# A change to a kernel

A Trainium2 kernel in raw Bass. Each change is traced through the code before it is run; then its result is given, and at the end why.

## The inputs

From the reference program:

~~~python
kernel_name = 'mk_gnn_resnorm_d4_gnn_r8_16e9f8'
~~~

The reference program's inputs, by name, type and shape:

~~~text
x: float32 [6250, 256]
src: int32 [100000]
dst: int32 [100000]
edge_attr3_1x1: float32 [100000, 1, 1]
edge_weight: float32 [100000]
L0_gnn_W1: float32 [256, 256]
L0_gnn_att_src1: float32 [4, 64]
L0_gnn_att_dst1: float32 [4, 64]
L0_gnn_b1: float32 [256]
L0_gnn_W2: float32 [256, 256]
L0_gnn_att_src2: float32 [4, 64]
L0_gnn_att_dst2: float32 [4, 64]
L0_gnn_b2: float32 [256]
L1_gnn_W1_rel: float32 [256, 256]
L1_gnn_b1: float32 [256]
L1_gnn_W1_root: float32 [256, 256]
L1_gnn_W2_rel: float32 [256, 256]
L1_gnn_b2: float32 [256]
L1_gnn_W2_root: float32 [256, 256]
L1_gnn_W3_rel: float32 [256, 256]
L1_gnn_b3: float32 [256]
L1_gnn_W3_root: float32 [256, 256]
L2_gnn_w1: float32 [256, 256]
L2_gnn_gamma1: float32 [256]
L2_gnn_beta1: float32 [256]
L2_gnn_w2: float32 [256, 256]
L2_gnn_eps_weight: float32 [1]
L2_gnn_gamma_h: float32 [256]
L2_gnn_beta_h: float32 [256]
L3_gnn_W: float32 [256, 256]
L3_gnn_w_att_src: float32 [1, 4, 64]
L3_gnn_w_att_dst: float32 [1, 4, 64]
~~~

## The kernel

This version passes the check below. Parts that the changes do not touch are left out, as marked.

~~~python
from contextlib import ExitStack
import concourse.bass as bass
from concourse import mybir
P = 128
N = 6250
E = 100000
D = 256
H = 4
C = D // H
NT = -(-N // P)
NTP = NT + NT % 2
NP = NTP * P
SP_, SC = 125, 800
U = 8
SLOTS = 4
BY_GATHER = 2
FAR = 2.0 ** 100
NCH = -(-(E // P + 1 + NT) // (U * SLOTS)) * U * SLOTS
EP = NCH * P
RUN = NCH // 32
RL = RUN * P
LOW, HIGH = 128, NT
RW = 4
MSG_ONE = D
MSG_P = D + 1
MSG_M = D + 1 + H
MSGW = D + 1 + 2 * H
NEG = -1.0e30
NO_NODE = -1.0
SLOPE = 0.2
EPS = 1e-5
ALU = mybir.AluOpType
ACT = mybir.ActivationFunctionType
AX = mybir.AxisListType
F32 = mybir.dt.float32
BF16 = mybir.dt.bfloat16
U16 = mybir.dt.uint16
I32 = mybir.dt.int32
assert E == SP_ * SC and NCH % (U * SLOTS) == 0 and NCH * P >= E + NT * (P - 1)
class Steps:
    def __init__(self, eng, sem):
        self.eng, self.sem, self.n = eng, sem, 0
    def __call__(self, ins):
        ins.then_inc(self.sem, 1)
        self.n += 1
        self.eng.wait_ge(self.sem, self.n)
def repeat_inner(ap, n):
    return ap.unsqueeze(2).to_broadcast([ap.shape[0], ap.shape[1], n])
def by_chunk(heads):
    return heads[:].rearrange("p h c -> p c h")
def pipeline(eng, *parts, slots=2):
    lags = [lag for _, lag in parts]
    peel = -(-(max(lags) + slots) // slots) * slots
    def step(n, r):
        for body, lag in parts:
            if not isinstance(n, int):
                body(n - lag if lag else n, (r - lag) % slots, False)
            elif 0 <= n - lag < NTP:
                body(n - lag, (n - lag) % slots, n - lag < slots)
    for n in range(peel):
        step(n, n % slots)
# ... lines 62 to 64 left out
    for n in range(NTP // slots * slots, NTP + max(lags)):
        step(n, n % slots)
def before(t, n):
    return isinstance(t, int) and t < n
def repeat_outer(ap, n):
    return ap.unsqueeze(1).to_broadcast([ap.shape[0], n, ap.shape[1]])
class Mem:
    def __init__(self, nc, ctx, phase):
        self.nc, self.ctx, self.phase, self.sems = nc, ctx, phase, []
    def sb(self, name, shape, dt=F32):
        return self.ctx.enter_context(self.nc.sbuf_tensor(f"{self.phase}_{name}", shape, dt))
    def ps(self, name, shape, dt=F32):
        return self.ctx.enter_context(self.nc.psum_tensor(f"{self.phase}_{name}", shape, dt))
    def sem(self, name):
        if not self.sems:
            self.ctx.callback(self.clear)
        self.sems.append(self.nc.alloc_semaphore(f"{self.phase}_{name}"))
        return self.sems[-1]
    def clear(self):
        self.nc.clear_and_free_semaphores(self.sems)
        self.nc.all_engine_barrier()
def setup_phase(nc, k, src, dst, ew, dist, x, table_x):
    with ExitStack() as ctx:
# ... lines 88 to 91 left out
        after = m.sb("after", [P, SC], I32)
        falls = m.sb("falls", [P, SC])
        fall = m.sb("fall", [P, 1])
        fall_ps = m.ps("fall_ps", [P, 512])
        const_all, fall_made, fall_summed = m.sem("const_all"), m.sem("fall_made"), m.sem("fall_summed")
        edges_in = m.sem("edges_in")
# ... lines 98 to 119 left out
        def _(pool):
            st = Steps(pool, const)
            pool.iota(k.chunk_no[:], [[P * P, NQ]], base=0, channel_multiplier=P,
                      allow_small_or_imprecise_dtypes=True)
            pool.iota(k.iota[:], [[1, P]], base=0, channel_multiplier=0,
                      allow_small_or_imprecise_dtypes=True)
            st(pool.memset(k.ident[:], 0.0))
            st(pool.affine_select(out=k.ident[:], in_=k.ident[:], compare_op=ALU.not_equal, fill=1.0,
                                  base=0, pattern=[[-1, P]], channel_multiplier=1))
            pool.iota(k.partition[:], [[0, 1]], base=0, channel_multiplier=1,
                      allow_small_or_imprecise_dtypes=True)
            st(pool.memset(k.before[:], 1.0))
            st(pool.affine_select(out=k.before[:], in_=k.before[:], compare_op=ALU.is_ge, fill=0.0,
                                  base=-1, pattern=[[1, P]], channel_multiplier=-1))
            pool.memset(k.ones[:], 1.0).then_inc(const_all, 1)
# ... lines 135 to 149 left out
        def _(pe):
            pe.wait_ge(const_all, 1)
            pe.wait_ge(fall_made, 1)
            pe.matmul(fall_ps[0:1, 0:1], fall[0:SP_], k.ones[0:SP_, 0:1], start=True, stop=True).then_inc(fall_summed, 1)
NQ = NCH // P + 1
def tiles_of_chunks(dve, st, k, ends, chunk_at):
    st(dve.tensor_tensor(chunk_at[:], repeat_inner(k.chunk_no[:], NT), repeat_outer(ends[:, 0:NT], NQ), ALU.is_ge))
    st(dve.tensor_reduce(k.tile_of[:], chunk_at[:], AX.X, ALU.add))
    st(dve.tensor_scalar(k.tile_of[:], k.tile_of[:], float(NT - 1), None, op0=ALU.min))
    for n, step in enumerate((MSGW, 3 * 2 * H)):
        st(dve.tensor_scalar(chunk_at[:, :, 0], k.tile_of[:], float(step), None, op0=ALU.mult))
        st(dve.tensor_copy(k.tile_off_i[:, n, :], chunk_at[:, :, 0]))
def place_sorted_phase(nc, k, rec_in, rec_to):
    with ExitStack() as ctx:
# ... lines 164 to 182 left out
        valid = m.sb("valid", [P, NQ, P])
        total_ps = m.ps("total_ps", [P, 512])
        dv, counted, masked = m.sem("dve"), m.sem("counted"), m.sem("masked")
        zero_made, rec_stored, totals_made, totals_summed = (
# ... lines 187 to 190 left out
        S = slice(0, SP_)
        nf, rest = NCH // P, NCH % P
        @block.sync
        def _(sp):
            sp.dma_start(rec_in[0:E].rearrange("(p s) w -> p (s w)", p=SP_),
                         k.rec[S].rearrange("p a b -> p (a b)")).then_inc(rec_stored, 16)
            sp.wait_ge(zero_made, 1)
            sp.dma_start(rec_in[E:E + P], zero[:]).then_inc(rec_stored, 16)
            sp.wait_ge(struck, 2)
            by_rows = rec_to.rearrange("(c e) w -> c (e w)", e=P)
            sp.dma_start(by_rows[0:nf * P].rearrange("(q p) x -> p q x", p=P),
                         rec[:, 0:nf].rearrange("p q e w -> p q (e w)")).then_inc(stored, 16)
            sp.dma_start(by_rows[nf * P:NCH], rec[0:rest, nf].rearrange("p e w -> p (e w)")).then_inc(stored, 16)
            sp.wait_ge(stored, 32)
        @block.gpsimd
        def _(pool):
            pool.wait_ge(rec_stored, 32)
            pool.wait_ge(off_made, 1)
            for q in range(NQ):
                pool.indirect_dma_start(
                    out=rec[:, q].rearrange("p e w -> p (e w)"), out_offset=None, in_=rec_in,
                    in_offset=bass.IndirectOffsetOnAxis(ap=off_i[:, q:q + 1], axis=0)).then_inc(rec_loaded, 16)
        @block.tensor
        def _(pe):
            pe.wait_ge(totals_made, 1)
            pe.matmul(total_ps[:, 0:NT], k.ones[S, :], totals[S, :], start=True, stop=True).then_inc(totals_summed, 1)
        @block.vector
        def _(dve):
# ... lines 219 to 224 left out
            def find(t, s):
                dve.tensor_scalar(mask[S, s], key[S], k.iota[S, bass.ds(t, 1)], None, op0=ALU.is_equal).then_inc(masked, 1)
            def count(t, s):
                dve.wait_ge(masked, t + 1)
                dve.tensor_reduce(totals[S, bass.ds(t, 1)], mask[S, s], AX.X, ALU.add).then_inc(counted, 1)
# ... lines 230 to 254 left out
            st(dve.tensor_tensor(shift[:], shift[:], size[:], ALU.add))
            st(dve.tensor_tensor(chunk_at[:], repeat_inner(k.tile_of[:], NT), repeat_outer(k.iota[:, 0:NT], NQ), ALU.is_equal))
            for of_tile, of_chunk in ((shift, off), (real_end, left)):
                st(dve.tensor_tensor(picked[:], chunk_at[:], repeat_outer(of_tile[:], NQ), ALU.mult))
                st(dve.tensor_reduce(of_chunk[:], picked[:], AX.X, ALU.add))
            st(dve.tensor_tensor(off[:], off[:], k.chunk_no[:], ALU.add))
# ... lines 261 to 264 left out
            for rows, qs in ((slice(0, P), slice(0, nf)), (slice(0, rest), slice(nf, NQ))):
                n = qs.stop - qs.start
                here = rec[rows, qs]
                st(dve.tensor_tensor(valid[rows, qs], repeat_outer(k.iota[rows, :], n), repeat_inner(left[rows, qs], P), ALU.is_lt))
                st(dve.tensor_scalar(here[:, :, :, 1], here[:, :, :, 1], -NO_NODE, None, op0=ALU.add))
                for w in range(RW):
# ... lines 271 to 279 left out
        def _(sp):
            for n in range(2):
                sp.dma_start(tile_dram[n, 0:nf * P].rearrange("(q p) -> p q", p=P), k.tile_off_i[:, n, 0:nf],
                             allow_slow_non_contiguous=True).then_inc(stored, 16)
                sp.dma_start(tile_dram[n, nf * P:NCH].rearrange("(p q) -> p q", q=1),
                             k.tile_off_i[0:NCH - nf * P, n, nf:nf + 1]).then_inc(stored, 16)
            sp.wait_ge(stored, 64)
            for n, row in enumerate((k.tile_off, k.tile_off_a)):
                sp.dma_start(row[0:1, :], tile_dram[n:n + 1, :]).then_inc(stored, 16)
            sp.wait_ge(stored, 96)
def sort_phase(nc, k, name, buckets, high, rec_to):
    CB = 8
    with ExitStack() as ctx:
# ... lines 293 to 310 left out
        before_ps = m.ps("before_ps", [P, 512])
        total_ps = m.ps("total_ps", [P, 512])
        dv = m.sem(f"dve")
        in_loop = m.sem(f"bucket_steps")
# ... lines 315 to 322 left out
        S = slice(0, SP_)
        @block.sync
        def _(sp):
            if high:
                sp.wait_ge(pads_made, 1)
                sp.dma_start(rec_to.rearrange("(p q) w -> p (q w)", p=P),
                             pads[:].rearrange("p a b -> p (a b)")).then_inc(pads_stored, 16)
        @block.vector
        def _(dve):
# ... lines 332 to 336 left out
            if high:
                st(dve.tensor_scalar(pos[S], key_i[S], 7, None, op0=ALU.arith_shift_right))
            else:
                st(dve.tensor_scalar(pos[S], key_i[S], LOW - 1, None, op0=ALU.bitwise_and))
            st(dve.tensor_copy(key[S], pos[S]))
# ... lines 342 to 344 left out
            with dve.Fori(0, buckets) as b:
                dve.tensor_scalar(mask[S], key[S], k.iota[S, bass.ds(b, 1)], None,
                                  op0=ALU.is_equal).then_inc(in_loop, 1)
                dve.wait_ge(in_loop, b * 4 + 1)
# ... lines 349 to 368 left out
            with dve.Fori(0, buckets) as b:
                dve.tensor_scalar(count[S], key[S], k.iota[S, bass.ds(b, 1)], base[S, bass.ds(b, 1)],
                                  op0=ALU.is_equal, op1=ALU.mult).then_inc(in_loop2, 1)
                dve.wait_ge(in_loop2, b * 2 + 1)
# ... lines 373 to 377 left out
        def _(pe):
            pe.wait_ge(totals_made, 1)
            pe.matmul(before_ps[:, 0:buckets], k.before[S, :], totals[S, 0:buckets], start=True, stop=True)
            pe.matmul(total_ps[:, 0:buckets], k.ones[S, :], totals[S, 0:buckets], start=True,
                      stop=True).then_inc(base_ps_made, 1)
        @block.scalar
        def _(act):
            def fill(s, at):
                act.copy(pos_ring[S, s, :], pos[S, bass.ds(at, CB)])
                act.copy(rec_ring[S, s].rearrange("p a b -> p (a b)"),
                         k.rec[S].rearrange("p a b -> p (a b)")[:, bass.ds(at * RW, CB * RW)]).then_inc(ring_full, 1)
            act.wait_ge(pos_made, 1)
            for s in range(2):
                fill(s, s * CB)
            with act.Fori(1, SC // CB // 2) as i:
                for s in range(2):
                    act.wait_ge(scattered[s], i * (16 * CB))
                    fill(s, (i * 2 + s) * CB)
# ... lines 396 to 414 left out
            def _(sp):
                sp.dma_start(k.rec[0:SP_].rearrange("p a b -> p (a b)"),
                             rec_to.rearrange("(p s) w -> p (s w)", p=SP_)).then_inc(loaded, 16)
                sp.wait_ge(loaded, 16)
def edges_phase(nc, k, rec_hi, rec_rows, flags_dram):
    with ExitStack() as ctx:
# ... lines 421 to 429 left out
        row = m.sb("row", [1, 3, P])
        tp = [m.ps(f"tp{n}", [P, P]) for n in range(2)]
        rows_ps = m.ps("rows_ps", [P, 512])
        rec_ps = [m.ps(f"rec_ps{n}", [P, RW, P]) for n in range(2)]
        loaded, dv, stored = m.sem("loaded"), m.sem("dve"), m.sem("stored")
        rec_turned, rec_made = m.sem("rec_turned"), m.sem("rec_made")
# ... lines 436 to 443 left out
        def _(sp):
            by_rows = rec_hi.rearrange("(c e) w -> c (e w)", e=P)
            sp.dma_start(rec_rows[:, 0:nf].rearrange("p q e w -> p q (e w)"),
                         by_rows[0:nf * P].rearrange("(q p) x -> p q x", p=P)).then_inc(loaded, 16)
            sp.dma_start(rec_rows[0:rest, nf].rearrange("p e w -> p (e w)"), by_rows[nf * P:NCH]).then_inc(loaded, 16)
            sp.wait_ge(breaks_made, 1)
            sp.dma_start(flags_dram, breaks[:]).then_inc(stored, 16)
            sp.wait_ge(stored, 16)
        @block.vector
        def _(dve):
# ... lines 454 to 457 left out
            dve.wait_ge(rec_made, len(columns))
            dve.tensor_copy(dst4[:], repeat_outer(rec[:, 1, :], H)).then_inc(dst4_made, 1)
            st(dve.tensor_copy(k.src[:], rec[:, 0, :]))
            st(dve.tensor_scalar(low_i[:], k.src[:], 7, None, op0=ALU.arith_shift_right))
# ... lines 462 to 522 left out
def codes_phase(nc, k, rec, codes_dram):
    nf, rest = NCH // P, NCH % P
    with ExitStack() as ctx:
        m = Mem(nc, ctx, "codes")
        ints = m.sb("ints", [P, 2, nf + 1, P], I32)
        low = m.sb("low", [P, 2, nf + 1, P], I32)
        none = m.sb("none", [P, nf + 1, P])
        codes = m.sb("codes", [P, 3, nf + 1, P], BF16)
        dv, made, stored = m.sem("dve"), m.sem("made"), m.sem("stored")
        block = ctx.enter_context(nc.Block())
        @block.sync
        def _(sp):
            sp.wait_ge(made, 1)
            for n in range(3):
                row = codes_dram[n].rearrange("(c e) -> c e", e=P)
                sp.dma_start(row[0:nf * P].rearrange("(q p) e -> p q e", p=P), codes[:, n, 0:nf]).then_inc(stored, 16)
                sp.dma_start(row[nf * P:NCH], codes[0:rest, n, nf]).then_inc(stored, 16)
            sp.wait_ge(stored, 96)
        @block.vector
        def _(dve):
            st = Steps(dve, dv)
            for rows, qs in ((slice(0, P), slice(0, nf)), (slice(0, rest), slice(nf, nf + 1))):
                at = (rows, qs)
                st(dve.tensor_scalar(none[at], rec[rows, qs, :, 1], 0.0, float(8 * P), op0=ALU.is_lt, op1=ALU.mult))
                for n in range(2):
                    st(dve.tensor_scalar(rec[rows, qs, :, n], rec[rows, qs, :, n], 0.0, None, op0=ALU.max))
                    st(dve.tensor_copy(ints[rows, n, qs], rec[rows, qs, :, n]))
                    st(dve.tensor_scalar(low[rows, n, qs], ints[rows, n, qs], P - 1, None, op0=ALU.bitwise_and))
                st(dve.tensor_tensor(codes[rows, 0, qs], low[rows, 1, qs], none[at], ALU.add))
                st(dve.tensor_copy(codes[rows, 1, qs], low[rows, 0, qs]))
                st(dve.tensor_scalar(ints[rows, 0, qs], ints[rows, 0, qs], 7, None, op0=ALU.arith_shift_right))
                st(dve.tensor_copy(codes[rows, 2, qs], ints[rows, 0, qs]))
            dve.sem_inc(made, 1)
class Ring:
    def __init__(self, m):
        self.messages = m.sb("messages", [P, SLOTS, U, MSGW])
        self.index = m.sb("index", [P, SLOTS, U], I32)
        self.gathered = [m.sem(f"gathered{s}") for s in range(SLOTS)]
    def gather(self, pool, table, s):
        for j in range(U):
            pool.indirect_dma_start(
                out=self.messages[:, s, j, 0:D], out_offset=None, in_=table,
                in_offset=bass.IndirectOffsetOnAxis(ap=self.index[:, s, j:j + 1], axis=0),
            ).then_inc(self.gathered[s], 16)
def aggregate_phase(nc, k, name, table, acc, scale, head_scale, softmax, width, started=None):
    with ExitStack() as ctx:
        m = Mem(nc, ctx, name)
        slots = started or Ring(m)
        ring, index, gathered = slots.messages, slots.index, slots.gathered
        member = m.sb("member", [P, 2, U, P])
        sums = [m.ps(f"sums{j}", [P, 512]) for j in range(U)]
        turn = m.sem("gather_turn")
        index_ready = m.sem("index_ready")
        set_up = m.sem("set_up")
        prepared = m.sem("prepared")
        member_made = m.sem("member_made")
        chunk_summed = m.sem("chunk_summed")
        chunk_added = m.sem("chunk_added")
        half_cleared = m.sem("half_cleared")
        block = ctx.enter_context(nc.Block())
        half = NTP * MSGW // 2
        assert head_scale == (started is not None)
        units = NCH // U
        @block.gpsimd
        def _(pool):
            if started:
                pool.memset(acc[:, half:], 0.0).then_inc(half_cleared, 1)
            with pool.Fori(1 if started else 0, units // SLOTS) as i:
                for s in range(SLOTS):
                    pool.wait_ge(index_ready, i * SLOTS + s + 1)
                    pool.sem_inc(turn, 1)
                    slots.gather(pool, table, s)
        @block.scalar
        def _(act):
            def fill(s, u, index_too):
                if softmax:
                    ins = act.copy(ring[:, s, :, MSG_P:MSG_P + H],
                                   by_chunk(k.numer)[:, bass.ds(u * U, U), :])
                if width > MSG_M:
                    ins = act.copy(ring[:, s, :, MSG_M:MSG_M + H],
                                   by_chunk(k.first_max)[:, bass.ds(u * U, U), :])
                if index_too:
                    ins = act.copy(index[:, s, :], k.src[:, bass.ds(u * U, U)])
                ins.then_inc(index_ready, 1)
            act.wait_ge(set_up, 1)
            for s in range(SLOTS):
                fill(s, s, not started)
            with act.Fori(1, units // SLOTS) as i:
                for s in range(SLOTS):
                    act.wait_ge(chunk_summed, i * (SLOTS * U) + (s + 1 - SLOTS) * U)
                    fill(s, i * SLOTS + s, True)
        @block.vector
        def _(dve):
            def begin(i, s):
                u = i * SLOTS + s
                dve.wait_ge(index_ready, u + 1)
                dve.tensor_tensor(member[:, s % 2], repeat_outer(k.iota[:], U),
                                  repeat_inner(k.local[:, bass.ds(u * U, U)], P), ALU.is_equal).then_inc(member_made, 1)
            def take(i, s):
                dve.wait_ge(gathered[s], i * (16 * U) + 16 * U)
                msgs = ring[:, s, :, 0:D]
                if scale is None:
                    dve.sem_inc(prepared, 1)
                elif head_scale:
                    heads = msgs.rearrange("p j (h f) -> p j h f", h=H)
                    weights = by_chunk(scale)[:, bass.ds((i * SLOTS + s) * U, U), :]
                    dve.tensor_tensor(heads, heads, weights.unsqueeze(3).to_broadcast([P, U, H, C]),
                                      ALU.mult).then_inc(prepared, 1)
                else:
                    u = i * SLOTS + s
                    dve.tensor_tensor(msgs, msgs, repeat_inner(scale[:, bass.ds(u * U, U)], D),
                                      ALU.mult).then_inc(prepared, 1)
            def add(i, s):
                u = i * SLOTS + s
                offs = nc.values_load_multi_w_load_instructions(
                    k.tile_off[0:1, bass.ds(u * U, U)], engines=(mybir.EngineType.DVE,),
                    min_val=0, max_val=(NT - 1) * MSGW, skip_runtime_bounds_check_because="made so")[1]
                for j in range(U):
                    dve.wait_ge(chunk_summed, u * U + (j + 1))
                    dve.wait_ge(chunk_added, u * U + (j + 1))
                    at = acc[:, bass.ds(offs[j], width)]
                    dve.tensor_tensor(at, at, sums[j][:, 0:width], ALU.add).then_inc(chunk_added, 1)
            dve.memset(ring[:, :, :, MSG_ONE], 1.0).then_inc(set_up, 1)
            begin(0, 0)
            if started:
                take(0, 0)
                dve.memset(acc[:, 0:half], 0.0).then_inc(chunk_added, 1)
                dve.wait_ge(half_cleared, 1)
            else:
                dve.memset(acc, 0.0).then_inc(chunk_added, 1)
                take(0, 0)
            with dve.Fori(0, units // SLOTS - 1) as i:
                for s in range(SLOTS):
                    following = (i + (s + 1) // SLOTS, (s + 1) % SLOTS)
                    begin(*following)
                    take(*following)
                    add(i, s)
            last = units // SLOTS - 1
            for s in range(SLOTS):
                following = (last, s + 1) if s + 1 < SLOTS else None
                if following:
                    begin(*following)
                    take(*following)
                add(last, s)
        @block.tensor
        def _(pe):
            def sum_unit(i, s, first):
                u = i * SLOTS + s
                pe.wait_ge(member_made, u + 1)
                pe.wait_ge(prepared, u + 1)
                for j in range(U):
                    if not first:
                        pe.wait_ge(chunk_added, u * U + (j + 2 - U))
                    pe.matmul(sums[j][:, 0:width], member[:, s % 2, j, :], ring[:, s, j, 0:width],
                              start=True, stop=True).then_inc(chunk_summed, 1)
            for s in range(SLOTS):
                sum_unit(0, s, s == 0)
            with pe.Fori(1, units // SLOTS) as i:
                for s in range(SLOTS):
                    sum_unit(i, s, False)
def project_phase(nc, k, name, table_in, w, att_src, att_dst, table_h):
    WE = D + 2 * H
    with ExitStack() as ctx:
        m = Mem(nc, ctx, name)
        w_sb = m.sb("w", [P, 2, WE])
        att = m.sb("att", [P, 2, D])
        prod = m.sb("prod", [P, 2, D])
        xin = m.sb("xin", [P, 4, D])
        xt = m.sb("xt", [P, 2, D])
        h_out = m.sb("h_out", [P, 4, D])
        xt_ps = [m.ps(f"xt_ps{s}", [P, 512]) for s in range(2)]
        h_ps = [m.ps(f"h_ps{s}", [P, 512]) for s in range(2)]
        w_in, dv = m.sem("w_in"), m.sem("dve")
        w_ready = m.sem("w_ready")
        loaded = [m.sem(f"loaded{s}") for s in range(4)]
        stored = [m.sem(f"stored{s}") for s in range(4)]
        turned, xt_made, summed, h_made = m.sem("turned"), m.sem("xt_made"), m.sem("summed"), m.sem("h_made")
        block = ctx.enter_context(nc.Block())
        @block.sync
        def _(sp):
            for c in range(2):
                sp.dma_start(w_sb[:, c, 0:D], w[c * P:(c + 1) * P, :]).then_inc(w_in, 16)
            for n, a in enumerate((att_src, att_dst)):
                flat = a.rearrange("h c -> (h c)") if len(a.shape) == 2 else a.rearrange("a h c -> (a h c)")
                sp.dma_start(att[:, n, :], flat.partition_broadcast(P)).then_inc(w_in, 16)
            def load(t, s, first):
                if not first:
                    sp.wait_ge(turned, t - 3)
                sp.dma_start(xin[:, s, :], table_in[bass.ds(t * P, P), :]).then_inc(loaded[s], 16)
            pipeline(sp, (load, 0), slots=4)
        @block.tensor
        def _(pe):
            pe.wait_ge(w_ready, 1)
            def turn(t, s, first):
                pe.wait_ge(loaded[s], (t - s) * 4 + 16)
                if not before(t, 2):
                    pe.wait_ge(xt_made, t - 1)
                for c in range(2):
                    ins = pe.transpose(xt_ps[s % 2][:, c * P:(c + 1) * P], xin[:, s, c * P:(c + 1) * P], k.ident[:])
                ins.then_inc(turned, 1)
            def multiply(t, s, first):
                pe.wait_ge(xt_made, t + 1)
                if not before(t, 2):
                    pe.wait_ge(h_made, t - 1)
                for c in range(2):
                    ins = pe.matmul(h_ps[s % 2][:, 0:WE], xt[:, s % 2, c * P:(c + 1) * P], w_sb[:, c, :],
                                    start=(c == 0), stop=(c == 1))
                ins.then_inc(summed, 1)
            pipeline(pe, (turn, 0), (multiply, 1), slots=4)
        @block.scalar
        def _(act):
            def take(t, s, first):
                act.wait_ge(turned, t + 1)
                if not first:
                    act.wait_ge(summed, t - 1)
                act.copy(xt[:, s, :], xt_ps[s][:, 0:D]).then_inc(xt_made, 1)
            pipeline(act, (take, 0))
        @block.vector
# ... lines 741 to 749 left out
            def take(t, s, first):
                dve.wait_ge(summed, t + 1)
                if not first:
                    dve.wait_ge(stored[s], (t - s) * 4)
                dve.tensor_copy(k.att[:, bass.ds(t * 2 * H, 2 * H)], h_ps[s % 2][:, D:WE])
                dve.tensor_copy(h_out[:, s, :], h_ps[s % 2][:, 0:D]).then_inc(h_made, 1)
            pipeline(dve, (take, 0), slots=4)
        @block.gpsimd
        def _(pool):
            def store(t, s, first):
                pool.wait_ge(h_made, t + 1)
                pool.dma_start(table_h[bass.ds(t * P, P), :], h_out[:, s, :]).then_inc(stored[s], 16)
            pipeline(pool, (store, 0), slots=4)
            for s in range(4):
                pool.wait_ge(stored[s], (NTP + 3 - s) // 4 * 16)
def lookup_phase(nc, k, name, codes_dram, att_dram, z, z_self):
    NS = H * NT
    LP = U - BY_GATHER
    with ExitStack() as ctx:
# ... lines 769 to 780 left out
        dst_sum = m.sb("dst_sum", [P, 2, U, 2 * H])
        src_ps = [m.ps(f"src_ps{s}", [P, LP, 256]) for s in range(2)]
        dst_ps = [m.ps(f"dst_ps{s}", [P, 512]) for s in range(2)]
        dv, parts_made = m.sem("dve"), m.sem("parts_made")
        codes_in = [m.sem(f"codes_in{s}") for s in range(SLOTS)]
        gathered = [m.sem(f"gathered{s}") for s in range(SLOTS)]
        turn = m.sem("gather_turn")
        index_ready, att_stored = m.sem("index_ready"), m.sem("att_stored")
# ... lines 789 to 793 left out
        def _(sp):
            sp.dma_start(att_dram.rearrange("(p t) a -> p (t a)", p=P), k.att[:]).then_inc(att_stored, 16)
            def load(u, s, first):
                if not first:
                    sp.wait_ge(member_made, u + 1 - SLOTS)
                at = u * (U * P)
                sp.dma_start(dst_codes[:, s], codes_dram[0, bass.ds(at, U * P)].partition_broadcast(P)).then_inc(codes_in[s], 16)
                sp.dma_start(src_codes[:, s], codes_dram[1:3, bass.ds(at, LP * P)].partition_broadcast(P)).then_inc(codes_in[s], 16)
            for s in range(SLOTS):
                load(s, s, True)
# ... lines 804 to 807 left out
        def _(act):
            def fill(s, u):
                act.copy(index[:, s, :], k.att_row[:, bass.ds(u * U + LP, BY_GATHER)]).then_inc(index_ready, 1)
            for s in range(SLOTS):
                fill(s, s)
            with act.Fori(1, units // SLOTS) as i:
                for s in range(SLOTS):
                    act.wait_ge(taken, i * SLOTS + (s + 1 - SLOTS))
                    fill(s, i * SLOTS + s)
        @block.gpsimd
        def _(pool):
            pool.wait_ge(att_stored, 16)
            with pool.Fori(0, units // SLOTS) as i:
                for s in range(SLOTS):
                    pool.wait_ge(index_ready, i * SLOTS + s + 1)
                    pool.sem_inc(turn, 1)
                    for j in range(BY_GATHER):
                        pool.indirect_dma_start(
                            out=rows[:, s, j, :], out_offset=None, in_=att_dram,
                            in_offset=bass.IndirectOffsetOnAxis(ap=index[:, s, j:j + 1], axis=0),
                        ).then_inc(gathered[s], 16)
        @block.vector
        def _(dve):
            st = Steps(dve, dv)
            for h in range(H):
                ins = dve.tensor_scalar(other[:, h, :], k.iota[:, 0:NT], k.partition[:], None, op0=ALU.is_equal)
            st(ins)
            st(dve.tensor_scalar(other[:], other[:], -1.0, FAR, op0=ALU.add, op1=ALU.mult))
# ... lines 836 to 842 left out
            def prepare(i, r):
                s = r % 2
                dve.wait_ge(codes_in[r], i * 32 + 32)
                dve.tensor_scalar(dst_member[:, s], dst_codes[:, r], k.partition[:], None, op0=ALU.is_equal)
                dve.tensor_scalar(src_member[:, s], src_codes[:, r], k.partition[:], None,
                                  op0=ALU.is_equal).then_inc(member_made, 1)
            def pick(i, r):
# ... lines 850 to 856 left out
                dve.wait_ge(dst_summed, u + 1)
                if z_self is not None:
                    zs = by_chunk(z_self)[:, bass.ds(u * U, U), :]
                    dve.tensor_tensor(zs, dst[:, :, 0:H], dst[:, :, H:], ALU.add)
                dve.wait_ge(gathered[r], i * (16 * BY_GATHER) + 16 * BY_GATHER)
                dve.tensor_tensor(by_chunk(z)[:, bass.ds(u * U + LP, BY_GATHER), :], rows[:, r, :, 0:H],
                                  dst[:, LP:, H:], ALU.add)
                dve.wait_ge(reduced, u + 1)
                dve.tensor_tensor(by_chunk(z)[:, bass.ds(u * U, LP), :], picked[:, s], dst[:, 0:LP, H:],
                                  ALU.add).then_inc(taken, 1)
            prepare(0, 0)
# ... lines 868 to 877 left out
        def _(pe):
# ... lines 879 to 901 left out
            with pe.Fori(1, units // 2) as i:
                for s in range(2):
                    look(i, s, False)
def softmax_phase(nc, k, name, flags_dram, z, z_self, scaled, ring, table):
    with ExitStack() as ctx:
        m = Mem(nc, ctx, name)
        breaks = m.sb("breaks", [P, RL + 1])
        z_scan = m.sb("z_scan", [P, RL])
        self_scan = m.sb("self_scan", [P, RL]) if z_self is not None else None
        fwd = m.sb("fwd", [P, RL])
        back = m.sb("back", [P, RL])
        row = m.sb("row", [1, 2, P + 2])
        carry = m.sb("carry", [P, 2])
        tp = [m.ps(f"tp{n}", [P, P]) for n in range(4)]
        row_ps = m.ps("row_ps", [P, 512])
        flags_in, dv = m.sem("flags_in"), m.sem("dve")
        leaky_made, turned, taken_v, taken_a = m.sem("leaky_made"), m.sem("turned"), m.sem("taken_dve"), m.sem("taken_act")
# ... lines 919 to 921 left out
        block = ctx.enter_context(nc.Block())
        both = z_self is not None
        by_run = lambda t: t[:].rearrange("p h (r c) -> p c (h r)", c=RUN)
        @block.sync
        def _(sp):
            sp.dma_start(breaks[:], flags_dram).then_inc(flags_in, 16)
        @block.tensor
        def _(pe):
# ... lines 930 to 938 left out
            for n, (source, at) in enumerate(((fwd, RL - 1), (back, 0))):
                pe.wait_ge(last_made, n + 1)
                pe.transpose(row_ps[0:1, 0:P], source[:, at:at + 1], k.ident[:]).then_inc(row_made, 1)
                pe.wait_ge(row_carried, n + 1)
                pe.transpose(row_ps[:, 256 + n:257 + n], row[0:1, 1, 0:P], k.ident[0:1, 0:1]).then_inc(carry_made, 1)
# ... lines 944 to 957 left out
        def _(pool):
            for s in range(SLOTS):
                pool.wait_ge(index_ready, s + 1)
                ring.gather(pool, table, s)
        @block.scalar
        def _(act):
            for s in range(SLOTS):
                act.copy(ring.index[:, s, :], k.src[:, s * U:(s + 1) * U]).then_inc(index_ready, 1)
            for c in range(RUN):
                act.wait_ge(turned, per * c + 1)
                act.copy(z_scan[:, c * P:(c + 1) * P], tp[c % 2][:]).then_inc(taken_a, 1)
            for c in range(RUN):
                act.wait_ge(turned, per * (RUN + c) + 1)
                act.copy(by_run(k.numer)[:, c], tp[c % 2][:]).then_inc(taken_a, 1)
            act.wait_ge(numer_made, 1)
            act.activation(k.numer[:], k.numer[:], ACT.Exp).then_inc(numer_made, 1)
# ... lines 974 to 987 left out
            def scan_fwd(initial):
                return dve.tensor_tensor_scan(fwd[:], breaks[:, 0:RL], z_scan[:], initial, op0=ALU.add, op1=ALU.max)
            def scan_back(initial):
                return dve.tensor_tensor_scan(back[:, ::-1], breaks[:, 1:RL + 1][:, ::-1], fwd[:, ::-1], initial,
                                              op0=ALU.add, op1=ALU.max)
# ... lines 993 to 1028 left out
SEG = 10
assert NTP % SEG == 0
def attention_end_phase(nc, k, name, acc, table_h, own, bias, residual, table_out):
    with ExitStack() as ctx:
# ... lines 1033 to 1048 left out
        def rows(table, ts):
            return table[ts.start * P:ts.stop * P, :].rearrange("(t p) d -> p t d", p=P)
        def by_tile(ap):
            return ap.unsqueeze(1).to_broadcast([P, SEG, D])
        @block.sync
        def _(sp):
            if own:
                sp.dma_start(bias_sb[:], bias.partition_broadcast(P)).then_inc(small_in, 16)
            for n, s, ts in segs:
                if n >= 2:
                    sp.wait_ge(seg_made, n - 1)
                if own:
                    sp.dma_start(h_in[:, s], rows(table_h, ts)).then_inc(h_loaded[s], 16)
                if residual is not None:
                    sp.dma_start(x_in[:, s], rows(residual, ts)).then_inc(x_loaded[s], 16)
        @block.scalar
        def _(act):
            if own:
                act.wait_ge(numer_ready, 1)
                act.activation(zn[:], zn[:], ACT.Exp).then_inc(numer_made, 1)
            if residual is None:
                for n, s, ts in segs:
                    act.wait_ge(seg_made, n + 1)
                    act.activation(acc3[:, ts, 0:D], acc3[:, ts, 0:D], ACT.Relu).then_inc(relu_made, 1)
                    act.wait_ge(relu_made, n + 1)
                    act.dma_start(rows(table_out, ts), acc3[:, ts, 0:D]).then_inc(stored, 16)
                act.wait_ge(stored, 16 * len(segs))
# ... lines 1076 to 1090 left out
        def _(dve):
# ... lines 1092 to 1112 left out
            for n, s, ts in segs:
# ... lines 1114 to 1123 left out
                else:
                    dve.wait_ge(*((x_biased, n + 1) if own else (x_loaded[s], 16 * (n // 2 + 1))))
                    dve.tensor_tensor(here, here, x_in[:, s], ALU.add).then_inc(seg_made, 1)
def layernorm_phase(nc, k, name, acc, table_out, out, made_stats=None):
# ... lines 1128 to 1140 left out
        def _(act):
            act.wait_ge(var_made, 1)
            act.activation(var[:], var[:], ACT.Sqrt, bias=eps[:]).then_inc(root_made, 1)
# ... lines 1144 to 1183 left out
def graph_conv_phase(nc, k, name, acc, table_in, w_rel, w_root, bias, table_out, residual, row_stats):
    with ExitStack() as ctx:
# ... lines 1186 to 1206 left out
        def _(sp):
            for n, w in enumerate((w_rel, w_root)):
                for c in range(2):
                    sp.dma_start(w_sb[:, 2 * n + c, :], w[c * P:(c + 1) * P, :]).then_inc(w_in, 16)
            sp.dma_start(bias_sb[:], bias.partition_broadcast(P)).then_inc(w_in, 16)
            def load(t, s, first):
                if not first:
                    sp.wait_ge(turned, t - 3)
                sp.dma_start(xin[:, s, :], table_in[bass.ds(t * P, P), :]).then_inc(loaded[s], 16)
            pipeline(sp, (load, 0), slots=4)
        @block.scalar
        def _(act):
            def place(t, s, first):
                if not first:
                    act.wait_ge(turned, t - 1)
                act.copy(agg[:, s, :], acc[:, bass.ds(t * MSGW, D)]).then_inc(agg_made, 1)
            def take(t, s, first):
                act.wait_ge(turned, t + 1)
                if not first:
                    act.wait_ge(summed, t - 1)
                act.copy(inT[:, s, :], t_ps[s][:]).then_inc(inT_made, 1)
            def exp(t, s, first):
                act.wait_ge(low_made, t + 1)
                act.activation(low[:, s, :], low[:, s, :], ACT.Exp).then_inc(exp_made, 1)
# ... lines 1231 to 1234 left out
            def turn(t, s, first):
                pe.wait_ge(agg_made, t + 1)
                pe.wait_ge(loaded[s], (t - s) * 4 + 16)
                if not before(t, 2):
                    pe.wait_ge(inT_made, t - 1)
                for n, source in enumerate((agg[:, s % 2], xin[:, s])):
                    for c in range(2):
                        ins = pe.transpose(t_ps[s % 2][:, (2 * n + c) * P:(2 * n + c + 1) * P],
                                           source[:, c * P:(c + 1) * P], k.ident[:])
                ins.then_inc(turned, 1)
            def multiply(t, s, first):
                pe.wait_ge(inT_made, t + 1)
                if not before(t, 2):
                    pe.wait_ge(y_summed, t - 1)
                for n in range(4):
                    ins = pe.matmul(y_ps[s % 2][:, 0:D], inT[:, s % 2, n * P:(n + 1) * P], w_sb[:, n, :],
                                    start=(n == 0), stop=(n == 3))
                ins.then_inc(summed, 1)
# ... lines 1253 to 1256 left out
            def start(t, s, first):
                b = s % 2
                dve.wait_ge(summed, t + 1)
                if not before(t, 2):
                    dve.wait_ge(y_made, t - 1)
                dve.tensor_tensor(y[:, b, :], y_ps[b][:, 0:D], bias_sb[:], ALU.add).then_inc(y_summed, 1)
                dve.wait_ge(y_summed, t + 1)
                dve.tensor_scalar(low[:, b, :], y[:, b, :], 0.0, None, op0=ALU.min).then_inc(low_made, 1)
# ... lines 1265 to 1280 left out
            def stat(t, s, first):
                dve.wait_ge(y_made, t + 1)
                dve.bn_stats(row_stats[:].rearrange("p t s -> p (t s)")[:, bass.ds(t * 6, 6)], acc[:, bass.ds(t * MSGW, D)])
# ... lines 1284 to 1287 left out
                def store(t, s, first):
                    pool.wait_ge(y_made, t + 1)
                    pool.dma_start(table_out[bass.ds(t * P, P), :], y_out[:, s, :]).then_inc(stored[s], 16)
# ... lines 1291 to 1294 left out
                def load_res(t, s, first):
                    if not first:
                        pool.wait_ge(y_made, t - 3)
                    pool.dma_start(res[:, s, :], residual[bass.ds(t * P, P), :]).then_inc(res_loaded[s], 16)
                pipeline(pool, (load_res, 0), slots=4)
def batch_norm_layer_phase(nc, k, name, acc, table_in, w1, gamma1, beta1, w2, eps_weight, gamma_h, beta_h, norm_dram, row_stats):
    NB = 512
    blocks = [(b, min(NB, NP - b)) for b in range(0, NP, NB)]
    with ExitStack() as ctx:
# ... lines 1304 to 1317 left out
        scale = m.sb("scale", [P, 2])
# ... lines 1319 to 1322 left out
        ps = [m.ps(f"ps{n}", [P, 512]) for n in range(6)]
# ... lines 1324 to 1345 left out
            def load(t, s, first):
                if not first:
                    sp.wait_ge(y_made, t - 3)
                sp.dma_start(xin[:, s, :], table_in[bass.ds(t * P, P), :]).then_inc(loaded[s], 16)
# ... lines 1350 to 1355 left out
            def load2(t, s, first):
                if not first:
                    sp.wait_ge(done2, t - 3)
                sp.dma_start(xin[:, s, :], table_in[bass.ds(t * P, P), :]).then_inc(loaded2[s], 16)
            pipeline(sp, (load2, 0), slots=4)
        @block.tensor
        def _(pe):
# ... lines 1363 to 1369 left out
            pe.wait_ge(deg_root, 1)
            pe.transpose(ps[2][:, 0:P], deg[:], k.ident[:]).then_inc(deg_turned, 1)
            pe.wait_ge(wT_made, 1)
            pe.wait_ge(degT_made, 1)
            def turn(t, s, first):
                pe.wait_ge(y_made, t + 1)
                if not first:
                    pe.wait_ge(yT_made, t - 1)
                for c in range(2):
                    ins = pe.transpose(ps[s][:, c * P:(c + 1) * P], yin[:, s, c * P:(c + 1) * P], k.ident[:])
                ins.then_inc(turned, 1)
            def multiply(t, s, first):
                pe.wait_ge(yT_made, t + 1)
                if not first:
                    pe.wait_ge(z_made, t - 1)
                for o in range(2):
                    for c in range(2):
                        ins = pe.matmul(ps[2 + s][:, o * P:(o + 1) * P], wT[:, 0, c, o * P:(o + 1) * P],
                                        yT[:, s, c * P:(c + 1) * P], start=(c == 0), stop=(c == 1))
                ins.then_inc(summed, 1)
# ... lines 1390 to 1401 left out
            def back(t, s, first):
                pe.wait_ge(yT_made, t + NTP + 1)
                if not first:
                    pe.wait_ge(done2, t - 1)
                for c in range(2):
                    ins = pe.transpose(ps[s][:, c * P:(c + 1) * P], yT[:, s, c * P:(c + 1) * P], k.ident[:])
                ins.then_inc(turned2, 1)
            pipeline(pe, (back, 0))
        @block.scalar
        def _(act):
            act.wait_ge(deg_made, 1)
            act.activation(deg[:, 0:NTP], deg[:, 0:NTP], ACT.Sqrt).then_inc(deg_made, 1)
            def tile(t, s, first):
                act.wait_ge(turned, t + 1)
                if not first:
                    act.wait_ge(summed, t - 1)
                act.copy(yT[:, s, :], ps[s][:, 0:D]).then_inc(yT_made, 1)
            pipeline(act, (tile, 0))
            def root_of_var(n):
                act.wait_ge(var_made, n + 1)
                act.activation(root[:], mv[:, :, 1], ACT.Sqrt, bias=eps[:]).then_inc(root_made, 1)
                act.wait_ge(scale_made, n + 1)
# ... lines 1424 to 1430 left out
            def out_tile(t, s, first):
                if first:
                    act.wait_ge(summed, NTP)
                else:
                    act.wait_ge(turned2, t - 1)
                for o in range(2):
                    ins = act.activation(yT[:, s, o * P:(o + 1) * P], zT[:, o, bass.ds(t * P, P)], ACT.Relu,
                                         bias=bias[:, o:o + 1], scale=scale[:, o:o + 1])
                ins.then_inc(yT_made, 1)
            pipeline(act, (out_tile, 0))
        @block.vector
        def _(dve):
# ... lines 1443 to 1449 left out
            dve.wait_ge(deg_turned, 1)
            dve.tensor_copy(degT[:], ps[2][:, 0:P]).then_inc(degT_made, 1)
            dve.wait_ge(w_turned, 1)
            for n in range(2):
# ... lines 1454 to 1456 left out
            def tile(t, s, first):
                dve.wait_ge(loaded[s], (t - s) * 4 + 16)
                if not before(t, 2):
                    dve.wait_ge(turned, t - 1)
                dve.scalar_tensor_tensor(yin[:, s % 2, :], xin[:, s, :], eps_w[:], acc[:, bass.ds(t * MSGW, D)],
                                         op0=ALU.mult, op1=ALU.add).then_inc(y_made, 1)
            def take(t, s, first):
                dve.wait_ge(summed, t + 1)
                dve.tensor_copy(zT[:, :, bass.ds(t * P, P)], ps[2 + s % 2][:, 0:D].rearrange("p (c n) -> p c n", c=2)).then_inc(z_made, 1)
            def stat_tile(t, s, first):
                w = max(0, min(P, N - t * P)) if isinstance(t, int) else P
                if w:
                    dve.wait_ge(z_made, t + 1)
                    for o in range(2):
                        dve.bn_stats(tile_stats[:, o, bass.ds(t * 6, 6)], zT[:, o, bass.ds(t * P, w)]).then_inc(stats_made, 1)
            pipeline(dve, (tile, 0), (take, 2), (stat_tile, 3), slots=4)
            dve.wait_ge(stats_made, 2 * NT)
            def stat(n, stats):
                for o in range(2):
                    st(dve.bn_aggr(mv[:, o, :], stats[:, o]))
                dve.sem_inc(var_made, 1)
                dve.wait_ge(root_made, n + 1)
                st(dve.reciprocal(root[:], root[:]))
                st(dve.tensor_tensor(scale[:], root[:], cols[:, 2 * n, :], ALU.mult))
                st(dve.tensor_tensor(bias[:], mv[:, :, 0], scale[:], ALU.mult))
                st(dve.tensor_tensor(bias[:], cols[:, 2 * n + 1, :], bias[:], ALU.subtract))
                dve.sem_inc(scale_made, 1)
# ... lines 1484 to 1495 left out
            def out_tile(t, s, first):
                dve.wait_ge(turned2, t + 1)
                dve.wait_ge(loaded2[s], (t - s) * 4 + 16)
                dve.scalar_tensor_tensor(acc[:, bass.ds(t * MSGW, D)], xin[:, s, :], 2.0, ps[s % 2][:, 0:D],
                                         op0=ALU.mult, op1=ALU.add).then_inc(done2, 1)
            def stat_rows(t, s, first):
                dve.wait_ge(done2, t + 1)
                dve.bn_stats(row_stats[:].rearrange("p t s -> p (t s)")[:, bass.ds(t * 6, 6)], acc[:, bass.ds(t * MSGW, D)])
# ... lines 1504 to 1506 left out
def build_program(nc, a, out):
    k = Shared()
    def dram(name, shape, dt=F32):
        return nc.dram_tensor(name, shape, dt).ap()
# ... lines 1511 to 1518 left out
        k.iota = m.sb("iota", [P, P])
        k.ident = m.sb("ident", [P, P])
        k.before = m.sb("before", [P, P])
# ... lines 1522 to 1562 left out
        def with_acc(name, body):
            with ExitStack() as ac:
                body(Mem(nc, ac, name).sb("acc", [P, NTP * MSGW])[:])
# ... lines 1566 to 1575 left out
                def rest(acc):
                    aggregate_phase(nc, k, f"{name}a", table_h, acc, k.numer if own else k.first_max, True, True,
                                    MSGW if own else MSG_M, ring)
                    attention_end_phase(nc, k, f"{name}e", acc, table_h, own, bias, residual, table_out)
                    if residual is not None:
                        layernorm_phase(nc, k, f"{name}n", acc, normed_to, last)
# ... lines 1582 to 1585 left out
        def conv(name, table_in, w_rel, w_root, bias, table_out, residual):
            def rest(acc):
                aggregate_phase(nc, k, f"{name}a", table_in, acc, None, False, False, D)
                graph_conv_phase(nc, k, f"{name}c", acc, table_in, w_rel, w_root, bias, table_out, residual, row_stats)
                if residual is not None:
                    layernorm_phase(nc, k, f"{name}n", acc, table_0, None, row_stats)
            with_acc(name, rest)
# ... lines 1593 to 1595 left out
        def batch(acc):
            aggregate_phase(nc, k, "l2a", table_0, acc, k.weight, False, False, MSG_P)
            batch_norm_layer_phase(nc, k, "l2b", acc, table_0, g2["w1"], g2["gamma1"], g2["beta1"], g2["w2"],
                                   g2["eps_weight"], g2["gamma_h"], g2["beta_h"], norm_dram, row_stats)
            layernorm_phase(nc, k, "l2n", acc, table_1, None, row_stats)
        with_acc("l2", batch)
        attention_layer("l3", table_1, g3["W"], g3["w_att_src"], g3["w_att_dst"], None, False, table_1, None, None, out)
def kernel(**inputs):
# ... lines 1604 to 1608 left out
    for name, value in inputs.items():
        arrays[name] = np.ascontiguousarray(value)
        args[name] = nc.dram_tensor(name, arrays[name].shape, mybir.dt.from_np(arrays[name].dtype),
                                    kind="ExternalInput").ap()
    out = nc.dram_tensor("out", (N, D), F32, kind="ExternalOutput").ap()
# ... lines 1614 to 1616 left out
~~~

## The check

Each version is built for the chip and then run in the instruction-level simulator with its race detector on. The run must end, and the outputs must be finite and agree with the reference within bounds. A version can fail by a data race, a semaphore race, a deadlock, NaN or inf, wrong values, a read of memory that it has not written, or a refusal by the build. The simulator fills memory that was never written with NaN and refuses most reads of bytes that still belong to an earlier tile. The race detector takes semaphore waits and drains, with what follows from them, as order. Queue order serves between TensorE's matmuls and transposes, except in the row-tile case below; on another engine it does not order a compute instruction's write after an earlier compute instruction's read, whatever the distance. It also counts as data races, when nothing orders them, two engines on one PSUM bank and 32-partition quadrant, reads included; two matmuls from different row tiles of one tiling mode into one bank and quadrant; and two Pool instructions in which different Q7 cores both read or both write the same 16 partitions, the cores being counted from each operand's start partition. A wait on an engine's compute instruction covers its earlier compute instructions. Most reads of SBUF or PSUM bytes last written under another tensor's name are refused, padding included.

## Change 1, to the kernel above

~~~diff
--- before.py
+++ after.py
@@ -571,6 +571,10 @@
         ring, index, gathered = slots.messages, slots.index, slots.gathered
         member = m.sb("member", [P, 2, U, P])
         sums = [m.ps(f"sums{j}", [P, 512]) for j in range(U)]
+        wide = H if head_scale else 1
+        scale_ps = [sums[U - 2][:, 272 + s * 32:272 + s * 32 + U * wide] for s in range(SLOTS)]
+        iota_ps = sums[U - 1][:, 384:384 + P]
+        iota_made = m.sem("iota_made")
         turn = m.sem("gather_turn")
         index_ready = m.sem("index_ready")
         set_up = m.sem("set_up")
@@ -601,6 +605,11 @@
                 if width > MSG_M:
                     ins = act.copy(ring[:, s, :, MSG_M:MSG_M + H],
                                    by_chunk(k.first_max)[:, bass.ds(u * U, U), :])
+                if head_scale:
+                    ins = act.copy(scale_ps[s].rearrange("p (c h) -> p c h", h=H),
+                                   by_chunk(scale)[:, bass.ds(u * U, U), :])
+                elif scale is not None:
+                    ins = act.copy(scale_ps[s], scale[:, bass.ds(u * U, U)])
                 if index_too:
                     ins = act.copy(index[:, s, :], k.src[:, bass.ds(u * U, U)])
                 ins.then_inc(index_ready, 1)
@@ -616,7 +625,7 @@
             def begin(i, s):
                 u = i * SLOTS + s
                 dve.wait_ge(index_ready, u + 1)
-                dve.tensor_tensor(member[:, s % 2], repeat_outer(k.iota[:], U),
+                dve.tensor_tensor(member[:, s % 2], repeat_outer(iota_ps, U),
                                   repeat_inner(k.local[:, bass.ds(u * U, U)], P), ALU.is_equal).then_inc(member_made, 1)
             def take(i, s):
                 dve.wait_ge(gathered[s], i * (16 * U) + 16 * U)
@@ -625,12 +634,11 @@
                     dve.sem_inc(prepared, 1)
                 elif head_scale:
                     heads = msgs.rearrange("p j (h f) -> p j h f", h=H)
-                    weights = by_chunk(scale)[:, bass.ds((i * SLOTS + s) * U, U), :]
+                    weights = scale_ps[s].rearrange("p (c h) -> p c h", h=H)
                     dve.tensor_tensor(heads, heads, weights.unsqueeze(3).to_broadcast([P, U, H, C]),
                                       ALU.mult).then_inc(prepared, 1)
                 else:
-                    u = i * SLOTS + s
-                    dve.tensor_tensor(msgs, msgs, repeat_inner(scale[:, bass.ds(u * U, U)], D),
+                    dve.tensor_tensor(msgs, msgs, repeat_inner(scale_ps[s], D),
                                       ALU.mult).then_inc(prepared, 1)
             def add(i, s):
                 u = i * SLOTS + s
@@ -643,6 +651,8 @@
                     at = acc[:, bass.ds(offs[j], width)]
                     dve.tensor_tensor(at, at, sums[j][:, 0:width], ALU.add).then_inc(chunk_added, 1)
             dve.memset(ring[:, :, :, MSG_ONE], 1.0).then_inc(set_up, 1)
+            dve.tensor_copy(iota_ps, k.iota[:]).then_inc(iota_made, 1)
+            dve.wait_ge(iota_made, 1)
             begin(0, 0)
             if started:
                 take(0, 0)
~~~

### Trace

1. Hunks in order.
 - Names: `scale_ps[s]` is a view of `sums[U - 2]`, that is `sums[6]`, columns 272+32s onward, `U * wide` long. `iota_ps` is columns 384:512 of `sums[7]`. One new semaphore, `iota_made`.
 - ACT `fill`: one more `act.copy` into `scale_ps[s]` when `scale` is not None.
 - DVE `begin`: the iota operand moves from `k.iota` (SBUF) to `iota_ps` (PSUM).
 - DVE `take`: the weights come from `scale_ps[s]` instead of `scale`.
 - DVE prologue: `tensor_copy(iota_ps, k.iota[:])` increments `iota_made`, followed by a wait for 1.

2. Columns and space. `sums[j]` is [P, 512] fp32, 2 KiB, one whole bank, and there are eight. Matmuls write `0:width` with width at most MSGW = 256+1+8 = 265. With `wide` = 4, slots take 272:304, 304:336, 336:368 and 368:400 of `sums[6]`. With `wide` = 1 each slot takes 8 columns. `iota_ps` occupies 384:512 of a different bank. No bytes overlap and no PSUM is added. One semaphore more is minor.

3. Operand rules. The Trainium skill's PSUM page allows a VectorE instruction at most one tensor input from PSUM. In `begin` the inputs are `iota_ps` (PSUM) and `k.local` (SBUF). In `take` they are `msgs` (SBUF) and `scale_ps[s]` (PSUM). Each has one PSUM tensor. The new PSUM writers, ACT copy and DVE copy, write into F32 tiles. GpSimd touches none of these bytes. The shapes agree: `(c h)` with h=4 over 32 columns gives [P, 8, 4]; `repeat_inner` on [P, 8] gives [P, 8, 256]; `repeat_outer(iota_ps, 8)` gives [P, 8, 128]. Nothing here earns a refusal.

4. First writes. Is `iota_ps` written before `begin(0, 0)` reads it? The copy increments `iota_made` and `dve.wait_ge(iota_made, 1)` stands before `begin(0, 0)`, so yes. Is `scale_ps[s]` written before `take`? `take` follows `begin` of the same unit, which holds `dve.wait_ge(index_ready, u + 1)`. The scale copy precedes the ACT instruction carrying that increment, or carries it itself, and a wait on an engine's compute instruction covers its earlier compute instructions. In a started ring `index_too` is False for the first four, so `ins` is the scale copy. Both first reads are covered.

5. Does a matmul with `start=True` destroy the parked columns? It clears written bits of the bank, not data, and it writes only `0:width`. The parked values survive, so no value fault arises from that.

6. Is slot reuse ordered for the bytes themselves? `fill(s, u)` waits for `chunk_summed` at `i*32 + (s+1-4)*8`, that is 8(u-3), the end of unit u-4's matmuls. Those waited for `prepared` u-3, which comes from `take(u-4)`, the last reader of that slot. The same-address reuse is therefore ordered, for example u = 4: wait 8, unit 0 summed, `take(0)` done.

7. Question: is the bank, as distinct from the address, ordered between DVE and PE for `iota_ps` in `sums[7]`? First trip, unit 0: `begin(0, 0)` makes `member_made` 1 and `take(0, 0)` makes `prepared` 1. PE runs `sum_unit(0, 0, True)`: waits for 1 and 1, has no `chunk_added` wait as `first` is True, and matmuls into banks 0 to 7. DVE meanwhile completes the accumulator setup and enters the loop: `begin(0, 1)` waits only for `index_ready` 2, then reads `iota_ps` in bank 7. Its next `chunk_summed` wait is in `add(0, 0)`, after `begin` and `take`. PE's matmul j = 7 of unit 0 waits for nothing that `begin(0, 1)` raises. In the non-started branch `chunk_added` is raised before `take(0, 0)`, which changes nothing. The `half_cleared` wait in the started branch speaks only of Pool.

8. Middle trip, u = 10: PE's j = 7 matmul waits for `member_made` 11, `prepared` 11 and `chunk_added` 10*8+1 = 81, all raised before DVE issues `begin` for unit 11. That `begin` waits for `index_ready` 12, raised by ACT's `fill` of unit 11, which waits for `chunk_summed` 64, unit 7. So a read of bank 7 over all partitions and a matmul write of bank 7 over all partitions have no order either way. The last `begin` shows the same against the preceding unit's matmul. The skill's PSUM page says that accesses by two engines to one bank and quadrant collide even at disjoint columns, and the hardware does not arbitrate. The check counts this as a data race.

9. Bank 6 as well, where a scale exists. `fill(u)` for u = 4 writes bank 6 once `chunk_summed` reaches 8. At that point DVE's `add` of unit 0 reads `sums[6][:, 0:width]`, after `chunk_summed` 7 and its own `chunk_added` 7, with no wait shared with that ACT write. PE's unit 1, j = 6, waits for `chunk_added` 8+8 = 16-8 = 8.

10. That last arithmetic, restated: u*8 + (6+2-8) = 8 for u = 1. It shows that unit 0's j = 6 `add` finished, because the initial memset supplied the first count. It says nothing of ACT's fill 4. In the prologue, `fill(1)` writes bank 6 while `take(0, 0)` may read it, with `index_ready` 1 the only requirement there. These are further unordered pairs.

11. Other failures. Semaphore increments to `index_ready`, `prepared` and `member_made` keep their counts, and no wait was removed, so no deadlock follows. `iota_made` has one incrementer and one waiter. Callers left out in part cannot change this, because the pairs lie within the printed phase and the iota one exists with `scale` None too.

12. Weighing: the bank 7 pair, DVE's iota read against PE's matmul, stands in every aggregation on every schedule as unordered, starting at unit 0. The bank 6 pairs add ACT against DVE and PE. Values would be right if nothing collided, so the forecast is a PSUM bank data race as the first failure.

Verdict before the run: it fails with a data race (chance of passing: 3 in 100).

### Result

The version failed with a data race.

~~~text
PsumBankConflict: PSUM bank conflict (core 0): DVE READ(l0aa_sums6) and the earlier Activation WRITE(l0aa_sums6) both use PSUM bank 6, partitions 0-31, and nothing orders them: the earlier instruction is Activation instruction #223 and engine DVE is only synchronized with Activation instructions through #214.
Prior Instruction I-3248 : ACT TensorCopy out=[dt.float32@l0aa_sums6_set+368:[[512, 128], [1, 32]]] in=[dt.float32@k_numer_set+24:[[3328, 128], [1, 8], [832, 4]]]  update:S[l0aa_index_ready]++1
Current Instruction I-3340 : DVE TensorTensor wait:S[l0ag_gathered0]>=128 out=[dt.float32@l0ag_messages_set:[[8480, 128], [265, 8], [1, 256]]] in=[dt.float32@l0ag_messages_set:[[8480, 128], [265, 8], [1, 256]], dt.float32@l0aa_sums6_set+272:[[512, 128], [1, 32], [0, 64]]] op=AluOpType.mult  update:S[l0aa_prepared]++1
~~~

## Trying a fix

Step 10 named it: `take(0, 0)` reads bank 6 at 272 while ACT #223, `fill(3)`, writes at 368; DVE knows ACT only through #214. Each scale slot and `iota_ps` need their own bank, so `sums` keeps two, which also cures steps 7 and 8.

~~~diff
--- before.py
+++ after.py
@@ -571,8 +571,8 @@
         ring, index, gathered = slots.messages, slots.index, slots.gathered
         member = m.sb("member", [P, 2, U, P])
-        sums = [m.ps(f"sums{j}", [P, 512]) for j in range(U)]
+        sums = [m.ps(f"sums{j}", [P, 512]) for j in range(2)]
         wide = H if head_scale else 1
-        scale_ps = [sums[U - 2][:, 272 + s * 32:272 + s * 32 + U * wide] for s in range(SLOTS)]
-        iota_ps = sums[U - 1][:, 384:384 + P]
+        scale_ps = [m.ps(f"scale_ps{s}", [P, 512])[:, 0:U * wide] for s in range(SLOTS)]
+        iota_ps = m.ps("iota_ps", [P, 512])[:, 0:P]
         iota_made = m.sem("iota_made")
         turn = m.sem("gather_turn")
@@ -650,5 +650,5 @@
                     dve.wait_ge(chunk_added, u * U + (j + 1))
                     at = acc[:, bass.ds(offs[j], width)]
-                    dve.tensor_tensor(at, at, sums[j][:, 0:width], ALU.add).then_inc(chunk_added, 1)
+                    dve.tensor_tensor(at, at, sums[j % len(sums)][:, 0:width], ALU.add).then_inc(chunk_added, 1)
             dve.memset(ring[:, :, :, MSG_ONE], 1.0).then_inc(set_up, 1)
             dve.tensor_copy(iota_ps, k.iota[:]).then_inc(iota_made, 1)
@@ -682,7 +682,7 @@
                 pe.wait_ge(prepared, u + 1)
                 for j in range(U):
-                    if not first:
-                        pe.wait_ge(chunk_added, u * U + (j + 2 - U))
-                    pe.matmul(sums[j][:, 0:width], member[:, s % 2, j, :], ring[:, s, j, 0:width],
+                    if not first or j >= len(sums):
+                        pe.wait_ge(chunk_added, u * U + (j + 2 - len(sums)))
+                    pe.matmul(sums[j % len(sums)][:, 0:width], member[:, s % 2, j, :], ring[:, s, j, 0:width],
                               start=True, stop=True).then_inc(chunk_summed, 1)
             for s in range(SLOTS):
~~~

Seven banks are used. Only DVE touches `iota_ps`; a refill of a scale bank follows `take` four units earlier through `chunk_summed` and `prepared`. With two sum banks, chunk n waits for `chunk_added` n, which is the add of chunk n - 2, as the memset supplies the first count. The risk is a deadlock from this tighter wait, but the adds it needs never wait for a later matmul. A pass is likely. Chance of passing: 90 in 100.

The patched version passed the check.

The pass confirms that the reported pair is gone, with no new deadlock in the simulator; the patched version was not run on a chip. It cures the fault and keeps ACT's refill. It gives up most of PE's lead over `add`: two chunks where eight banks allowed eight. "need their own bank" overstates it: waits that order the engines on a shared bank would also do. No run tested the `iota_ps` move alone.

## Why change 1 failed

Two engines on one PSUM bank and quadrant need an order even at disjoint columns; the check and the skill's PSUM page both say so. Before the change the weights came from SBUF, where no bank rule applies. A chip would be exposed too: the page measured a ScalarE write against a VectorE read as `PSUM_COLLISION` when they overlap, with mostly wrong data read. This kernel on a chip is not run.

The trace in hindsight. Step 10 decided it: its pair, a prologue fill against `take(0, 0)` in bank 6, is the reported one, with `fill(3)` for `fill(1)`. Step 12 gave first place to the bank 7 pair instead.

Step 9, "8+8 = 16-8 = 8": false as written; 8 + (6+2-8) = 8, which step 10 restates.
Step 10, "`index_ready` 1 the only requirement there": `take` also waits for `gathered[0]` >= 128, which orders nothing of ACT past `fill(0)`.

The failing run confirms the bank 6 prologue pair alone. The bank 7 race of steps 7 and 8 follows from the code but went unreported. The patched version has neither: PE and ACT never touch the bank of `iota_ps`, and each scale slot has a bank of its own that PE never touches, so that ACT's write of slot 3 and DVE's read of slot 0 fall in different banks. Within one slot's bank, `index_ready` orders each fill before its `take`, and `chunk_summed` with `prepared` orders the refill after it.

To carry over. When an operand is parked in spare columns of a PSUM bank, list every engine that touches any column of that bank, and check order between each pair, all slots and the prologue included, by bank and quadrant rather than by address.
